# A change to a kernel

A Trainium2 kernel in raw Bass. Each change is traced through the code before it is run; then its result is given, and at the end why.

## The inputs

From the reference program:

~~~python
kernel_name = 'mk_perceiver_d2_seqx_r4_b8f390'
~~~

The reference program's inputs, by name, type and shape:

~~~text
x: float32 [16, 64, 256]
ctx_1024: float32 [16, 1601, 256]
mask_BxS_ik1: int32 [16, 64]
L0_xattn_Wq: float32 [256, 256]
L0_xattn_bq: float32 [256]
L0_xattn_Wk: float32 [256, 256]
L0_xattn_bk: float32 [256]
L0_xattn_Wv: float32 [256, 256]
L0_xattn_bv: float32 [256]
L0_xattn_Wfc: float32 [256, 256]
L0_xattn_bfc: float32 [256]
L0_attn_W_DQ: float32 [128, 16]
L0_attn_W_UQ: float32 [16, 128]
L0_attn_W_DKV: float32 [256, 16]
L0_attn_W_UKV: float32 [32, 256]
L0_attn_W_QR: float32 [64, 16]
L0_attn_W_KR: float32 [64, 16]
L0_attn_W_O: float32 [16, 16]
L0_attn_q_norm_w: float32 [16]
L0_attn_k_norm_w: float32 [16]
L0_ffn_tile_sigs: float32 [8, 32]
L0_ffn_W: float32 [8, 256, 256]
L0_ffn_b: float32 [8, 256]
L1_xattn_Wq: float32 [256, 256]
L1_xattn_bq: float32 [256]
L1_xattn_Wk: float32 [256, 256]
L1_xattn_bk: float32 [256]
L1_xattn_Wv: float32 [256, 256]
L1_xattn_bv: float32 [256]
L1_attn_W_in: float32 [2056, 256]
L1_attn_conv_w: float32 [512, 1, 4]
L1_attn_conv_b: float32 [512]
L1_attn_A_log: float32 [8, 64]
L1_attn_D: float32 [8]
L1_attn_dt_bias: float32 [8]
L1_attn_W_out: float32 [256, 512]
L1_ffn_gate_w: float32 [64, 256]
L1_ffn_gate_bias: float32 [64]
L1_ffn_We_gate: float32 [64, 256, 128]
L1_ffn_We_up: float32 [64, 256, 128]
L1_ffn_We_down: float32 [64, 128, 256]
L1_ffn_Ws_gate: float32 [256, 128]
L1_ffn_Ws_up: float32 [256, 128]
L1_ffn_Ws_down: float32 [128, 256]
~~~

## The kernel

This version passes the check below. Parts that the changes do not touch are left out, as marked.

~~~python
import math
from contextlib import ExitStack
import numpy as np
import concourse.bass as bass
from concourse import mybir
F32 = mybir.dt.float32
I32 = mybir.dt.int32
BF16 = mybir.dt.bfloat16
ALU = mybir.AluOpType
ACT = mybir.ActivationFunctionType
AX = mybir.AxisListType.X
ds = bass.ds
P = 128
B, S, D = 16, 64, 256
T = B * S
NT = T // P
DH = D // P
NK = 1601
KC = NK // P
# ... lines 20 to 27 left out
E, FE = 64, 128
# ... lines 29 to 32 left out
def bc(ap, axis, n):
    shape = list(ap.shape)
    shape.insert(axis, n)
    return ap.unsqueeze(axis).broadcast_to(shape)
def wait(eng, sem, value):
    if isinstance(value, int) and value <= 0:
        return
    eng.wait_ge(sem, value)
def perceiver(nc, a, out):
    with ExitStack() as ctx:
        def sb(name, shape, dt=F32, own=ctx, side="left"):
            return own.enter_context(nc.sbuf_tensor(name, shape, dt, side=side))
        def sem(name, own=ctx):
            return own.enter_context(nc.semaphore(name))
        ps = ctx.enter_context(nc.psum_tensor("ps", [P, 8, 512], F32))
        xt = sb("xt", [P, NT, D])
        xn = sb("xn", [P, NT, D])
        xnT = sb("xnT", [P, DH, T])
        ident = sb("ident", [P, P])
# ... lines 52 to 58 left out
        y_rows = nc.dram_tensor("y_rows", (P * P + T * 8, D), F32).ap()
        s_x = sem("x_loaded")
# ... lines 61 to 65 left out
        s_tr = sem("ln_tile_transposed")
        s_cp = sem("ln_xnT_copied")
        ln_done, ln_groups = [0], [0]
        def plan_norm(*ends):
            r, g0 = ln_done[0], ln_groups[0]
            ln_done[0] += 1
            ln_groups[0] += len(ends)
            return r, g0, tuple(zip((0,) + ends[:-1], ends))
        def norm_stats(p):
            nc.vector.bn_stats(stats[:, ds(p, 1), :].rearrange("p o x -> p (o x)"), xt[:, ds(p, 1), :].rearrange("p o d -> p (o d)"))
        def norm_moments(dve, plan, g, counted=0):
            a_, b_ = plan[2][g]
            for j in range(max(a_, counted), b_):
                nc.vector.bn_stats(stats[:, j, :], xt[:, j, :])
            dve.drain()
            for j in range(a_, b_):
                nc.vector.bn_aggr(mv[:, j, :], stats[:, j, :])
            dve.drain()
            nc.vector.tensor_scalar_add(vare[:, a_:b_], mv[:, a_:b_, 1], 1e-5).then_inc(s_stat, 1)
        def norm_roots(pool, plan, g):
            a_, b_ = plan[2][g]
            pool.wait_ge(s_stat, plan[1] + g + 1)
            nc.gpsimd.tensor_tensor(rstd[:, a_:b_], vare[:, a_:b_], neghalf[:, 0:b_ - a_], ALU.pow).then_inc(s_rstd, 1)
        def norm_apply(dve, plan, g):
            dve.wait_ge(s_rstd, plan[1] + g + 1)
# ... lines 91 to 110 stand in the diff
            def put(self, name, shape, src, dt=F32):
                t = sb("w_" + name, shape, dt, own=self.own, side=self.side)
                self.loads.append((t[:], src, self.s))
                return t
            def plain(self, name, src, dt=F32):
                return self.put(name, list(a[src].shape), a[src], dt)
            def rows(self, name, src):
                n = a[src].shape[0] // P
                return self.put(name, [P, n, a[src].shape[1]], a[src].rearrange("(h p) e -> p h e", h=n))
            def on_all(self, name, src):
                return self.put(name, [P, a[src].shape[0]], a[src].partition_broadcast(P))
# ... lines 122 to 148 stand in the diff
                          a["ctx_T"][ds(q * 4, 4), :, :].rearrange("x p k -> p x k")).then_inc(s[u], 16)
        def load_rows(eng, q, u, ctxN, s):
            eng.dma_start(ctxN[:, u, :, 0:KC, :].rearrange("p b c d -> p b (c d)"),
                          a["ctx_1024"][ds(q * 2, 2), 0:KC * P, :].rearrange("b (p c) d -> p b (c d)", c=KC)
                          ).then_inc(s[u], 16)
            eng.dma_start(ctxN[0:KR, u, :, KC, :],
                          a["ctx_1024"][ds(q * 2, 2), KC * P:NK, :].rearrange("b p d -> p b d")).then_inc(s[u], 16)
# ... lines 156 to 167 stand in the diff
        s_ex = sem("x_exp_done")
        s_pt = sem("x_probs_transposed")
        s_pca = sem("x_probsT_copied_act")
        s_pcv = sem("x_probsT_copied_dve")
        s_pv = sem("x_pv_done")
# ... lines 173 to 187 stand in the diff
            r = x_done[0]
            p0 = r * NT
# ... lines 190 to 254 stand in the diff
            ssum = own("ssum", [P, 2])
            rsum = own("rsum", [P, 2])
            groups = [(0, 4), (4, 8), (8, 12), (12, 13)]
            with nc.Block(no_gpsimd_drain=True) as block:
                def pe_scores(pe, p, u, q):
                    wait(pe, s_qc, (p + p0) + 1)
                    pe.wait_ge(s_ctxT[u], q * 16 + rt + 16)
                    wait(pe, s_ex, (p + p0))
# ... lines 263 to 268 left out
                    mm.then_inc(s_sc, 1)
                def pe_transposes(pe, p, u):
                    pe.wait_ge(s_ex, (p + p0) + 1)
                    for g, (c0, c1) in enumerate(groups):
                        if g < 2:
                            wait(pe, s_pca if g == 0 else s_pcv, 2 * (p + p0))
                        else:
                            pe.wait_ge(s_pca if g == 2 else s_pcv, 2 * (p + p0) + 1)
                        for c in range(c0, c1):
                            k = P if c < KC else KR
                            src = prob[:, u, c:KC * P:KC] if c < KC else prob[:, u, KC * P:NK]
                            mm = pe.transpose(ps[0:k, 4 + g % 2, (c - c0) * P:(c - c0 + 1) * P], src, ident[:])
                        mm.then_inc(s_pt, 1)
                def pe_pv(pe, p, u, q):
                    pe.wait_ge(s_pca, 2 * (p + p0) + 2)
                    pe.wait_ge(s_pcv, 2 * (p + p0) + 2)
                    pe.wait_ge(s_ctx[u], q * 32 + rr + 32)
                    wait(pe, s_un, (p + p0))
                    if not (isinstance(p, int) and p < 2):
                        pe.wait_ge(s_res, p + p0 - 1)
# ... lines 289 to 291 left out
                            mm = pe.matmul(ps[64 * b:64 * b + 64, 6, 0:D], pT[0:k, u, c, 64 * b:64 * b + 64],
                                           ctxN[0:k, u, b, c, :], start=c == 0, stop=c == NC_ - 1)
                    mm.then_inc(s_pv, 1)
# ... lines 295 to 350 stand in the diff
                    step(2, 0, 1, 0)
                    with pe.Fori(1, NT // 2 - 1) as i:
# ... lines 353 to 359 stand in the diff
                    norm_turn(pe, following, 0, 2)
# ... lines 361 to 367 stand in the diff
                    if prep:
                        prep.values(pe)
                    norm_turn(pe, following, 4, 6)
                    if prep:
                        prep.scores(pe)
                    norm_turn(pe, following, 6, NT)
                def vec_max(dve, p, u):
                    dve.wait_ge(s_sc, (p + p0) + 1)
# ... lines 376 to 379 left out
                    nc.vector.tensor_tensor(nb[:, u:u + 1], rowc[:, ds(p, 1)], en[:, u:u + 1], ALU.subtract).then_inc(s_mx, 1)
                def copy_group(eng, op, p, u, g, s):
                    c0, c1 = groups[g]
                    eng.wait_ge(s_pt, 4 * (p + p0) + g + 1)
                    if not (isinstance(p, int) and p < 2):
                        wait(eng, s_pv, (p + p0) - 1)
# ... lines 386 to 388 left out
                def vec_norm(dve, p, u):
                    dve.wait_ge(s_pv, (p + p0) + 1)
                    if not (isinstance(p, int) and p < 2):
                        wait(dve, s_ut, (p + p0) - 1)
# ... lines 393 to 395 left out
                def vec_residual(dve, p):
                    dve.wait_ge(s_omm, p + p0 + 1)
# ... lines 398 to 403 stand in the diff
                        nc.vector.memset(neghalf[:], -0.5)
# ... lines 405 to 437 stand in the diff
                        step(i * 2 + 2, 0)
                    if prep:
                        prep.constants(dve)
# ... lines 441 to 452 left out
                def act_exp(act, p, u):
                    act.wait_ge(s_mx, (p + p0) + 1)
                    if not (isinstance(p, int) and p < 2):
                        wait(act, s_pt, 4 * (p + p0) - 4)
                        wait(act, s_un, (p + p0) - 1)
                    nc.scalar.activation(prob[:, u, :], ps[:, 0:4, :].rearrange("p a n -> p (a n)")[:, 0:NK], ACT.Exp,
                                         bias=nb[:, u:u + 1], scale=1.0 / 16, accum_out=ssum[:, u:u + 1]).then_inc(s_ex, 1)
# ... lines 460 to 500 stand in the diff
                    norm_copies(act, following, 6, NT)
                @block.gpsimd
# ... lines 503 to 521 stand in the diff
                    norm_roots(pool, following, 1)
                @block.sync
                def _(sp):
                    def step(p, u, last=False):
                        if not last:
                            sp.wait_ge(s_sc, (p + p0) + 1)
                            load_columns(sp, p + 2, u, ctxT, s_ctxT)
                        if not (isinstance(p, int) and p < 1):
                            sp.wait_ge(s_pv, (p + p0))
# ... lines 531 to 540 left out
        def weights_latent(st):
            W = Weights(st, sem("latent_weights_loaded"))
# ... lines 543 to 553 left out
        def latent_preparation(w, st, sem):
# ... lines 555 to 663 left out
        def latent_and_ffn(w, prep, x1, sem):
# ... lines 665 to 675 left out
            def latent_attention():
                st = ExitStack()
                own = lambda name, shape, dt=F32: sb("la_" + name, shape, dt, own=st)
                HT = T // 2
# ... lines 680 to 850 left out
                with nc.Block(no_gpsimd_drain=True) as block:
# ... lines 852 to 861 left out
                    def _(pe):
                        def scores(j):
# ... lines 864 to 873 left out
                            mm.then_inc(s_sc, 1)
# ... lines 875 to 902 left out
                    def _(dve):
                        def soft(j):
                            u = j % 2
                            dve.wait_ge(s_sc, j + 1)
# ... lines 907 to 912 left out
                        def norm(j):
# ... lines 914 to 919 left out
                            nc.vector.tensor_tensor(av[:, u, :, :], o[:, :, 0:HD0], bc(rden[:, u, :], 2, HD0), ALU.mult).then_inc(s_nm, 1)
# ... lines 921 to 936 left out
                    def _(act):
                        for j in range(NT):
# ... lines 939 to 944 left out
                            for g in range(2):
                                act.wait_ge(s_pt, 2 * j + g + 1)
                                nc.scalar.copy(pT[:, u, 4 * g:4 * g + 4, :],
# ... lines 948 to 954 stand in the diff
                yo = sb("ffn_rows", [P, 4, 2, D], F32, own=st)
                yt = xn
                s_wd = sem("ffn_weights_placed_dve")
                s_wa = sem("ffn_weights_placed_act")
                s_wp = sem("ffn_weights_placed_pool")
                s_mm = sem("ffn_product")
                s_bias = sem("ffn_bias_added")
                s_yo = [sem("ffn_rows_copied_act"), sem("ffn_rows_copied_dve")]
# ... lines 963 to 968 left out
                with nc.Block(no_gpsimd_drain=True) as block:
                    def digits_of(eng, u):
                        return eng.value_load(choice[0:1, u // 2:u // 2 + 1], min_val=0, max_val=8 ** 8 - 1)
                    def place(eng, op, u, digits, which, s):
                        wait(eng, s_mm, u - RING + 1)
                        for g in which:
                            t = (digits >> (3 * (4 * (u % 2) + g))) & 7
                            op(wp[:, u % RING, g, :, :], wf[:, ds(t * DH, DH), :]).then_inc(s, 1)
# ... lines 977 to 991 left out
                    def _(pool):
                        pool.wait_ge(s_fw, n_fw)
                        for u in range(0, 16, 2):
# ... lines 995 to 997 left out
                            nc.gpsimd.tensor_tensor(xt[:, u // 2, :], xt[:, u // 2, :], fbias[:], ALU.add).then_inc(s_bias, 1)
                    @block.tensor
                    def _(pe):
                        pe.matmul(ps[:, 7, 0:D], sel[:].rearrange("t b s -> t (b s)"), fb[:], start=True, stop=True).then_inc(s_fb, 1)
                        for u in range(16):
                            pe.wait_ge(s_wd, 2 * u + 2)
                            pe.wait_ge(s_wa, sum(len(by_act(x)) for x in range(u + 1)))
                            pe.wait_ge(s_wp, sum(len(by_pool(x)) for x in range(u + 1)))
                            for h in range(DH):
                                for g in range(4):
                                    s0 = (4 * u + g) % (S // 2)
# ... lines 1009 to 1014 stand in the diff
                            act.wait_ge(s_yo[0], 2 * q + 2)
                            act.wait_ge(s_yo[1], 2 * q + 2)
# ... lines 1017 to 1021 left out
                        for u in range(16):
# ... lines 1023 to 1025 left out
                            if u in (4, 8):
                                take(act, nc.scalar.copy, u // 2 - 2, s_yo[0])
                            if u == 10:
                                move(0)
# ... lines 1030 to 1035 stand in the diff
                        dve.wait_ge(s_fb, 1)
                        nc.vector.tensor_copy(fbias[:], ps[:, 7, 0:D]).then_inc(s_fbc, 1)
                        for u in range(16):
                            if u % 2 == 0:
                                digits = digits_of(dve, u)
                            place(dve, nc.vector.tensor_copy, u, digits, (0, 2), s_wd)
                            if u in (6, 10):
# ... lines 1043 to 1058 stand in the diff
                     cw=W.plain("cw", "L1_attn_conv"), cb=W.plain("cb", "L1_attn_conv_b"), al=W.plain("al", "L1_attn_A_log"),
                     dcol=W.put("dcol", [P, CI], a["L1_attn_D2"][0].partition_broadcast(P)),
                     dcol2=W.put("dcol2", [P, CI], a["L1_attn_D2"][1].partition_broadcast(P)),
                     dtb=W.on_all("dtb", "L1_attn_dt_bias"), c_sel=W.plain("c_sel", "c_segments"), c_lvl=W.plain("c_lvl", "c_levels"))
            w["loaded"], w["loads"] = W.s, 16 * len(W.loads)
            return w, W.loads
        def state_space(w, w_moe, sync_first):
            st = ExitStack()
# ... lines 1067 to 1069 left out
            s_w, n_w = w["loaded"], w["loads"]
# ... lines 1071 to 1082 left out
            PC = 4 * S
# ... lines 1084 to 1109 left out
            s_sc = sem("ss_segments_copied")
# ... lines 1111 to 1525 left out
        def experts(w):
# ... lines 1527 to 1564 left out
            tiles = own("tiles", [P, E])
# ... lines 1566 to 1875 left out
            with nc.Block(no_gpsimd_drain=True) as block:
# ... lines 1877 to 2026 left out
                def _(sp):
# ... lines 2028 to 2037 left out
                    first = whole_fours(sp)
                    second = halves_fours(sp)
# ... lines 2040 to 2056 left out
            with nc.Block(no_gpsimd_drain=True) as block:
                @block.sync
                def _(sp):
# ... lines 2060 to 2062 left out
                    for j in range(NT):
                        src = y_rows[P * P + j * 8 * P:P * P + (j + 1) * 8 * P, :].rearrange("(p k) d -> p (k d)", k=8)
                        if j < NT - 1:
                            sp.dma_start(yg[:, j, :], src).then_inc(s_yg[j], 16)
                        else:
                            sp.dma_start(yg[:, j, 0:4 * D], src[:, 0:4 * D]).then_inc(s_yg[j], 16)
                            sp.dma_start(yg[:, j, 4 * D:8 * D], src[:, 4 * D:8 * D]).then_inc(s_yl2, 16)
# ... lines 2070 to 2081 left out
                def _(act):
                    for j in range(1, NT, 2):
                        for k in range(8):
                            ins = nc.scalar.activation(diag[:, j // 2, k, :], ident[:], ACT.Copy, scale=w8[:, j, k:k + 1])
                        ins.then_inc(s_dg, 1)
                    for j in range(NT):
                        act.wait_ge(s_ya, j + 1)
                        act.dma_start(out.rearrange("(j b) s d -> j (b s) d", b=2)[j], xt[:, j, :]).then_inc(s_out, 16)
                    act.wait_ge(s_out, 16 * NT)
                @block.vector
                def _(dve):
                    for j in range(NT):
                        if j % 2 == 0:
                            dve.wait_ge(s_yg[j], 16)
                            y = yg[:, j, :].rearrange("p (k d) -> p k d", k=8)
                            for k in range(8):
                                ins = nc.vector.scalar_tensor_tensor(xt[:, j, :], y[:, k, :], w8[:, j, k:k + 1], xt[:, j, :], ALU.mult, ALU.add)
                                dve.drain()
                        else:
                            dve.wait_ge(s_ws, j // 2 + 1)
                            ins = nc.vector.tensor_tensor(xt[:, j, :], xt[:, j, :], ps[:, j // 2, 0:D], ALU.add)
                        ins.then_inc(s_ya, 1)
            st.close()
        lat = ExitStack()
        w_la, loads_la = weights_latent(lat)
        used, signals = [], ExitStack()
        def passing(name):
            used.append(signals.enter_context(nc.semaphore(name)))
            return used[-1]
# ... lines 2111 to 2121 stand in the diff
            load_columns(sp, 1, 1, bufs0[1], s_ctxT)
            load_rows(sp, 1, 1, bufs0[0], s_ctx)
        cross_attention("x0", w_x0, True, bufs0, x0_first, lambda sp: issue(sp, loads_la), prep)
        x0.close()
        x1 = ExitStack()
        def x1_memory():
            bufs1 = context_buffers("x1", x1)
            w_x1, loads_x1 = weights_x1(x1)
            def first(sp):
                issue(sp, loads_x1)
                load_columns(sp, 0, 0, bufs1[1], s_ctxT)
                load_rows(sp, 0, 0, bufs1[0], s_ctx)
            def second(sp):
# ... lines 2135 to 2141 stand in the diff
        def x1_second(sp):
# ... lines 2143 to 2149 stand in the diff
        w_moe, loads_moe = weights_moe(moe)
        state_space(w_mix, w_moe, lambda sp: issue(sp, loads_moe))
        mix.close()
        experts(w_moe)
        moe.close()
def _constants():
# ... lines 2156 to 2168 left out
    for l in range(LV):
        w = 32 >> l
        mid = tc // (2 * w) * 2 * w + w - 1
        right = tc > mid
# ... lines 2173 to 2243 left out
~~~

## The check

Each version is built for the chip and then run in the instruction-level simulator with its race detector on. The run must end, and the outputs must be finite and agree with the reference within bounds. A version can fail by a data race, a semaphore race, a deadlock, NaN or inf, wrong values, a read of memory that it has not written, or a refusal by the build. The simulator fills memory that was never written with NaN and refuses most reads of bytes that still belong to an earlier tile.

## Change 1, to the kernel above

~~~diff
--- before.py
+++ after.py
@@ -91,20 +91,22 @@
             for j in range(*plan[2][g]):
                 nc.vector.tensor_scalar(xn[:, j, :], xt[:, j, :], mv[:, j, 0:1], rstd[:, j:j + 1],
                                         ALU.subtract, ALU.mult).then_inc(s_xn, 1)
-        def norm_turn(pe, plan, j0, j1):
+        def norm_turn(pe, plan, j0, j1, place=None):
             r = plan[0]
             for j in range(j0, j1):
                 pe.wait_ge(s_xn, r * NT + j + 1)
-                wait(pe, s_cp, r * NT + j - 3 if j > 3 else 0)
+                wait(pe, s_cp, r * NT + j - 3 if j > 3 and not place else 0)
+                bank, col = place(j) if place else (j % 4, 0)
                 for h in range(DH):
-                    mm = pe.transpose(ps[:, j % 4, h * P:(h + 1) * P], xn[:, j, h * P:(h + 1) * P], ident[:])
+                    mm = pe.transpose(ps[:, bank, col + h * P:col + (h + 1) * P], xn[:, j, h * P:(h + 1) * P], ident[:])
                 mm.then_inc(s_tr, 1)
-        def norm_copies(act, plan, j0, j1):
+        def norm_copies(act, plan, j0, j1, place=None):
             r = plan[0]
             for j in range(j0, j1):
-                act.wait_ge(s_tr, r * NT + j + 1)
+                act.wait_ge(s_tr, r * NT + (j | 1 if place else j) + 1)
+                bank, col = place(j) if place else (j % 4, 0)
                 nc.scalar.copy(xnT[:, :, j * P:(j + 1) * P],
-                               ps[:, j % 4, 0:D].rearrange("p (h t) -> p h t", h=DH)).then_inc(s_cp, 1)
+                               ps[:, bank, col:col + D].rearrange("p (h t) -> p h t", h=DH)).then_inc(s_cp, 1)
         class Weights:
             def __init__(self, own, s, side="left"):
                 self.own, self.s, self.loads, self.side = own, s, [], side
@@ -122,27 +124,75 @@
         def issue(eng, loads):
             for dst, src, s in loads:
                 eng.dma_start(dst, src).then_inc(s, 16)
+        def joined_weights(l, w, r, banks, st, side):
+            wq, wk, bq, bk = (w[k] for k in ("wq", "wk", "bq", "bk"))
+            b_turn, b_joined, b_small = banks
+            class joined:
+                turned = sb(l + "turned", [P, DH, D], own=st, side=side)
+                small = sb(l + "joined_biases", [P, D + 3], own=st, side=side)
+                def pe_turn(pe, src, bank):
+                    for h in range(DH):
+                        for g in range(DH):
+                            mm = pe.transpose(ps[:, bank, g * D + h * P:g * D + (h + 1) * P], src[:, h, g * P:(g + 1) * P], ident[:])
+                    mm.then_inc(s_wt, 1)
+                def pe_join(pe, right, bank):
+                    for h in range(DH):
+                        for g in range(DH):
+                            mm = pe.matmul(ps[:, bank, h * D:(h + 1) * D], joined.turned[:, g, h * P:(h + 1) * P], right[:, g, :],
+                                           start=g == 0, stop=g == DH - 1)
+                    mm.then_inc(s_wp, 1)
+                def pe_queries(pe):
+                    pe.wait_ge(w["loaded"], w["loads"])
+                    joined.pe_turn(pe, wq, b_turn)
+                    for e in range(DH):
+                        for g in range(DH):
+                            pe.matmul(ps[:, b_small, D + 1 + e:D + 2 + e], wk[:, g, e * P:(e + 1) * P], bq[:, g:g + 1],
+                                      start=g == 0, stop=g == DH - 1)
+                    pe.wait_ge(s_wf, 2 * r + 1)
+                    joined.pe_join(pe, wk, b_joined)
+                def pe_constants(pe):
+                    for g in range(DH):
+                        pe.matmul(ps[:, b_small, 0:D], bk[:, g:g + 1].broadcast_to([P, P]), joined.turned[:, g, :],
+                                  start=g == 0, stop=g == DH - 1)
+                    for g in range(DH):
+                        mm = pe.matmul(ps[:, b_small, D:D + 1], bq[:, g:g + 1].broadcast_to([P, P]), bk[:, g:g + 1],
+                                       start=g == 0, stop=g == DH - 1)
+                    mm.then_inc(s_wp, 1)
+                def act_queries(act):
+                    act.wait_ge(s_wt, 2 * r + 1)
+                    nc.scalar.copy(joined.turned[:].rearrange("p h d -> p (h d)"), ps[:, b_turn, :]).then_inc(s_wf, 1)
+                    act.wait_ge(s_wp, 4 * r + 1)
+                    nc.scalar.copy(joined.small[:, D + 1:D + 3], ps[:, b_small, D + 1:D + 3])
+                    nc.scalar.copy(wq[:].rearrange("p h d -> p (h d)"), ps[:, b_joined, :]).then_inc(s_wc, 1)
+                def act_constants(act):
+                    act.wait_ge(s_wp, 4 * r + 2)
+                    nc.scalar.copy(joined.small[:, 0:D + 1], ps[:, b_small, 0:D + 1]).then_inc(s_wc, 1)
+            return joined
         def weights_x0(st):
             W = Weights(st, sem("x0_query_weights_loaded"))
             W2 = Weights(st, sem("x0_weights_loaded"))
-            w = dict(wq=W.rows("x0_wqT", "L0_xattn_WqT"), bq=W.plain("x0_bq", "L0_xattn_bq"),
-                     wk=W.rows("x0_wk", "L0_xattn_Wk"), bk=W.plain("x0_bk", "L0_xattn_bk"),
-                     maski=W.put("maski", [P, T], a["mask_BxS_ik1"].rearrange("b s -> (b s)").partition_broadcast(P), I32),
-                     maskci=W.plain("maskci", "mask_col", I32),
+            W1 = Weights(st, sem("x0_masks_loaded"))
+            w = dict(wq=W.rows("x0_wqT", "L0_xattn_WqT"), wk=W.rows("x0_wk", "L0_xattn_Wk"),
+                     bq=W.plain("x0_bq", "L0_xattn_bq"), bk=W.plain("x0_bk", "L0_xattn_bk"),
+                     maskci=W1.plain("maskci", "mask_col", I32),
+                     maski=W1.put("maski", [P, T], a["mask_BxS_ik1"].rearrange("b s -> (b s)").partition_broadcast(P), I32),
                      wv=W2.rows("x0_wvT", "L0_xattn_WvT"), wfc=W2.rows("x0_wfcT", "L0_xattn_WfcT"),
                      bv=W2.plain("x0_bv", "L0_xattn_bv"), bout=W2.on_all("x0_bfc", "L0_xattn_bfc"))
             w["maskf"] = w["maski"][:].bitcast(F32)
             w["maskcf"] = w["maskci"][:].bitcast(F32)
             w["negc"] = sb("negc", [P, NT], own=st)
             w["loaded"], w["loads"] = W.s, 16 * len(W.loads)
+            w["loaded1"], w["loads1"] = W1.s, 16 * len(W1.loads)
             w["loaded2"], w["loads2"] = W2.s, 16 * len(W2.loads)
-            return w, W.loads, W2.loads
+            w["joined"] = joined_weights("x0", w, 0, (4, 5, 6), st, "left")
+            return w, W.loads, W1.loads, W2.loads
         def weights_x1(st):
             W = Weights(st, sem("x1_weights_loaded"), "right")
             w = dict(wq=W.rows("x1_wq", "L1_xattn_Wq"), wk=W.rows("x1_wkT", "L1_xattn_WkT"), wv=W.rows("x1_wv", "L1_xattn_Wv"),
                      bq=W.plain("x1_bq", "L1_xattn_bq"), bk=W.plain("x1_bk", "L1_xattn_bk"), bv=None,
                      bout=W.on_all("x1_bv", "L1_xattn_bv"))
             w["loaded"], w["loads"] = w["loaded2"], w["loads2"] = W.s, 16 * len(W.loads)
+            w["joined"] = joined_weights("x1", w, 1, (0, 1, 2), st, "right")
             return w, W.loads
         def load_columns(eng, q, u, ctxT, s):
             eng.dma_start(ctxT[:, u, :, :, :].rearrange("p b h k -> p (b h) k"),
@@ -156,12 +206,13 @@
         s_ctx = [sem(f"ctx_rows_loaded{u}") for u in range(2)]
         s_ctxT = [sem(f"ctx_cols_loaded{u}") for u in range(2)]
         x_done = [0]
-        s_qmm = sem("x_q_product")
-        s_q = sem("x_q_ready")
+        s_wt = sem("x_weight_turned")
+        s_wf = sem("x_weight_copied")
+        s_wp = sem("x_weight_product")
+        s_wc = sem("x_joined_weight_ready")
+        s_bo = sem("x0_out_bias_ready")
         s_q2mm = sem("x_qk_product")
-        s_qb = sem("x_q_dot_bk")
         s_q2 = sem("x_qk_ready")
-        s_rc = sem("x_constants_ready")
         s_qc = sem("x_qcur_ready")
         s_sc = sem("x_scores_done")
         s_mx = sem("x_max_taken")
@@ -173,15 +224,13 @@
         s_un = sem("x_u_normalised")
         s_ut = sem("x_u_transposed")
         s_uc = sem("x_uT_copied")
-        s_vmm = sem("x_v_product")
-        s_v = sem("x_v_ready")
         s_omm = sem("x_out_product")
         s_res = sem("x_residual_added")
         s_bias = sem("x_out_bias_added")
         def context_buffers(l, own):
             return (sb(l + "ctxN", [P, 2, 2, NC_, D], own=own, side="right"),
                     sb(l + "ctxT", [P, 2, 2, DH, NK], own=own, side="right"))
-        def cross_attention(l, weights, masked, bufs, sync_first, sync_second, prep=None):
+        def cross_attention(l, weights, masked, bufs, sync_first, sync_second, prep=None, arrive=None):
             st = ExitStack()
             rt = x_done[0] * 16 * (NT // 2)
             rr = x_done[0] * 32 * (NT // 2)
@@ -190,65 +239,47 @@
             x_done[0] += 1
             ctxN, ctxT = bufs
             w = weights
-            plan, following = plan_norm(4, 8), plan_norm(6, 8)
+            plan, following = plan_norm(2, NT), plan_norm(6, NT)
             lr = plan[0]
             own = lambda name, shape, dt=F32: sb(l + name, shape, dt, own=st)
             wq, wk, wv, bq, bk, bv = (w[k] for k in ("wq", "wk", "wv", "bq", "bk", "bv"))
             s_w = w["loaded"]
-            QT = xn[:].rearrange("p j d -> p (j d)").rearrange("p (h t) -> p h t", h=DH)
-            Q2T = xnT
+            joined = w["joined"]
+            turned, small = joined.turned, joined.small
+            Q2 = own("Q2", [P, NT, DH, P])
             rowc = own("rowc", [P, NT])
-            def pe_queries(pe, n, banks):
+            def late_place(j):
+                return (4, 6, 7)[j // 2 - 1], j % 2 * D
+            first, second, third = (0, 2), (2, 4), (4, 8)
+            def pe_queries(pe, tiles, place, apart=True):
+                t0, t1 = tiles
                 for e in range(DH):
+                    bank, col = place[e]
                     for h in range(DH):
-                        mm = pe.matmul(ps[:, banks[e], :], wq[:, h, e * P:(e + 1) * P], xnT[:, h, n * 512:(n + 1) * 512],
+                        mm = pe.matmul(ps[:, bank, col:col + (t1 - t0) * P], wq[:, h, e * P:(e + 1) * P], xnT[:, h, t0 * P:t1 * P],
                                        start=h == 0, stop=h == DH - 1)
-                    mm.then_inc(s_qmm, 1)
-            def pe_carried(pe, n, banks):
-                pe.wait_ge(s_q, 4 * r + 2 * n + 2)
+                    if apart or e == DH - 1:
+                        mm.then_inc(s_q2mm, 1)
+            def vec_queries(dve, tiles, place, counts):
+                t0, t1 = tiles
                 for e in range(DH):
-                    for h in range(DH):
-                        mm = pe.matmul(ps[:, banks[e], :], wk[:, h, e * P:(e + 1) * P], QT[:, h, n * 512:(n + 1) * 512],
-                                       start=h == 0, stop=h == DH - 1)
-                    mm.then_inc(s_q2mm, 1)
-            def pe_constants(pe, n, bank):
-                for j in range(4):
-                    for h in range(DH):
-                        mm = pe.matmul(ps[:, bank, j:j + 1], QT[:, h, (4 * n + j) * P:(4 * n + j + 1) * P], bk[:, h:h + 1],
-                                       start=h == 0, stop=h == DH - 1)
-                mm.then_inc(s_qb, 1)
-            def act_queries(act, n, banks):
-                for e in range(DH):
-                    act.wait_ge(s_qmm, 4 * r + 2 * n + e + 1)
-                    nc.scalar.activation(QT[:, e, n * 512:(n + 1) * 512], ps[:, banks[e], :], ACT.Identity,
-                                         bias=bq[:, e:e + 1]).then_inc(s_q, 1)
-            def vec_carried(dve, n, banks):
-                for e in range(DH):
-                    dve.wait_ge(s_q2mm, 4 * r + 2 * n + e + 1)
-                    dst = Q2T[:, e, n * 512:(n + 1) * 512]
+                    bank, col = place[e]
+                    dve.wait_ge(s_q2mm, 5 * r + counts[e])
+                    dst = Q2[:, t0:t1, e, :]
+                    src = ps[:, bank, col:col + (t1 - t0) * P].rearrange("p (j t) -> p j t", j=t1 - t0)
                     if masked:
-                        ins = nc.vector.tensor_tensor(dst, ps[:, banks[e], :], w["maskf"][:, n * 512:(n + 1) * 512], ALU.mult)
+                        ins = nc.vector.scalar_tensor_tensor(dst, src, small[:, D + 1 + e:D + 2 + e],
+                                                             w["maskf"][:, t0 * P:t1 * P].rearrange("p (j t) -> p j t", j=t1 - t0),
+                                                             ALU.add, ALU.mult)
                     else:
-                        ins = nc.vector.tensor_copy(dst, ps[:, banks[e], :])
+                        ins = nc.vector.tensor_scalar(dst, src, small[:, D + 1 + e:D + 2 + e], None, ALU.add)
                     ins.then_inc(s_q2, 1)
-            def vec_constants(dve, n, bank):
-                dve.wait_ge(s_qb, 2 * r + n + 1)
-                tiles = slice(4 * n, 4 * n + 4)
-                if masked:
-                    nc.vector.scalar_tensor_tensor(rowc[:, tiles], ps[:, bank, 0:4], 1.0 / 16, w["maskcf"][:, tiles],
-                                                   ALU.mult, ALU.mult).then_inc(s_rc, 1)
-                    dve.drain()
-                    nc.vector.tensor_tensor(rowc[:, tiles], rowc[:, tiles], w["negc"][:, tiles], ALU.add)
-                    dve.drain()
-                else:
-                    nc.vector.tensor_scalar(rowc[:, tiles], ps[:, bank, 0:4], 1.0 / 16, None, ALU.mult).then_inc(s_rc, 1)
-                    dve.drain()
+            place_first, place_second, place_third = ((4, 0), (5, 0)), ((5, 0), (5, D)), ((4, 0), (5, 0))
             qcur = own("qcur", [P, 2, DH, P])
             prob = own("prob", [P, 2, NK])
             pT = own("pT", [P, 2, NC_, P])
             un = own("un", [P, 2, D])
             UT = own("UT", [P, 2, DH, P])
-            vT = own("vT", [P, 2, DH, P])
             mx = own("mx", [P, 2])
             en = own("en", [P, 2])
             nb = own("nb", [P, 2])
@@ -295,56 +326,61 @@
                 def pe_ut(pe, p, u):
                     pe.wait_ge(s_un, (p + p0) + 1)
                     wait(pe, s_uc, (p + p0))
-                    if masked:
-                        wait(pe, s_v, p)
                     for h in range(DH):
                         mm = pe.transpose(ps[:, 7, h * P:(h + 1) * P], un[:, u, h * P:(h + 1) * P], ident[:])
                     mm.then_inc(s_ut, 1)
-                def pe_v(pe, p, u):
-                    if masked:
-                        if isinstance(p, int) and p == 0:
-                            pe.wait_ge(w["loaded2"], w["loads2"])
-                        pe.wait_ge(s_uc, p + 1)
-                        for e in range(DH):
-                            for h in range(DH):
-                                mm = pe.matmul(ps[:, 7, D + e * P:D + (e + 1) * P], wv[:, h, e * P:(e + 1) * P], UT[:, u, h, :],
-                                               start=h == 0, stop=h == DH - 1)
-                        mm.then_inc(s_vmm, 1)
                 def pe_out(pe, p, u):
-                    if masked:
-                        pe.wait_ge(s_v, p + 1)
-                    else:
-                        pe.wait_ge(s_uc, p + p0 + 1)
-                    src, ww = (vT, w["wfc"]) if masked else (UT, wv)
+                    pe.wait_ge(s_uc, p + p0 + 1)
                     for h in range(DH):
-                        mm = pe.matmul(ps[:, 6, D:2 * D], src[:, u, h, :], ww[:, h, :], start=h == 0, stop=h == DH - 1)
+                        mm = pe.matmul(ps[:, 6, D:2 * D], UT[:, u, h, :], wv[:, h, :], start=h == 0, stop=h == DH - 1)
                     mm.then_inc(s_omm, 1)
+                def pe_join_values(pe):
+                    pe.wait_ge(s_wf, 2)
+                    for g in range(DH):
+                        mm = pe.matmul(ps[:, 6, 0:D], bv[:, g:g + 1].broadcast_to([P, P]), w["wfc"][:, g, :], start=g == 0, stop=g == DH - 1)
+                    mm.then_inc(s_wp, 1)
+                    pe.wait_ge(s_uc, 1)
+                    joined.pe_join(pe, w["wfc"], 7)
+                    pe.wait_ge(s_bo, 1)
                 @block.tensor
                 def _(pe):
                     if r == 0:
                         pe.wait_ge(s_const, 16)
-                    norm_turn(pe, plan, 0, NT)
-                    pe.wait_ge(s_w, w["loads"])
-                    pe.wait_ge(s_cp, lr * NT + NT)
-                    pe_queries(pe, 0, (0, 1))
-                    pe_carried(pe, 0, (4, 5))
-                    pe_constants(pe, 0, 2)
-                    pe.wait_ge(s_rc, 2 * r + 1)
+                    if masked:
+                        joined.pe_queries(pe)
+                    norm_turn(pe, plan, 0, 2)
+                    pe.wait_ge(s_wc, 3 * r + 1)
+                    pe.wait_ge(s_cp, lr * NT + 2)
+                    pe_queries(pe, first, place_first)
+                    if masked:
+                        joined.pe_constants(pe)
                     pe_scores(pe, 0, 0, 0)
-                    pe_queries(pe, 1, (6, 7))
+                    norm_turn(pe, plan, 2, 4, late_place)
+                    pe.wait_ge(s_wc, 3 * r + 2)
+                    norm_turn(pe, plan, 4, NT, late_place)
+                    pe.wait_ge(s_cp, lr * NT + 4)
+                    pe_queries(pe, second, place_second, False)
+                    pe.wait_ge(s_q2, 6 * r + 4)
                     pe_transposes(pe, 0, 0)
-                    pe_carried(pe, 1, (6, 7))
-                    pe.wait_ge(s_q2, 4 * r + 4)
-                    pe_constants(pe, 1, 7)
                     def step(p, u, q, qb):
                         pe_scores(pe, p, u, q)
-                        if not (isinstance(p, int) and p < 2):
-                            pe_v(pe, p - 2, u)
+                        if isinstance(p, int) and p == 1:
+                            pe.wait_ge(s_pca, 2 * p0 + 2)
+                            pe.wait_ge(s_pcv, 2 * p0 + 2)
+                            pe.wait_ge(s_cp, lr * NT + NT)
+                            pe_queries(pe, third, place_third)
+                        if masked and isinstance(p, int) and p == 2:
+                            pe_join_values(pe)
                         pe_pv(pe, p - 1, 1 - u, qb)
+                        if isinstance(p, int) and p == 1:
+                            pe.wait_ge(s_q2, 6 * r + 6)
                         pe_transposes(pe, p, u)
-                        if isinstance(p, int) and p == 1:
-                            pe.wait_ge(s_rc, 2 * r + 2)
+                        if masked and isinstance(p, int) and p == 2:
+                            pe.wait_ge(s_wc, 3)
                         pe_ut(pe, p - 1, 1 - u)
+                        if masked and isinstance(p, int) and p == 1:
+                            pe.wait_ge(w["loaded2"], w["loads2"])
+                            joined.pe_turn(pe, wv, 6)
                         if not (isinstance(p, int) and p < 2):
                             pe_out(pe, p - 2, u)
                     step(1, 1, 0, 0)
@@ -353,7 +389,6 @@
                         step(i * 2 + 1, 1, i, i)
                         step(i * 2 + 2, 0, i + 1, i)
                     step(NT - 1, 1, NT // 2 - 1, NT // 2 - 1)
-                    pe_v(pe, NT - 2, 0)
                     pe_pv(pe, NT - 1, 1, NT // 2 - 1)
                     if prep:
                         prep.composites(pe)
@@ -361,7 +396,6 @@
                     pe_ut(pe, NT - 1, 1)
                     pe_out(pe, NT - 2, 0)
                     norm_turn(pe, following, 2, 3)
-                    pe_v(pe, NT - 1, 1)
                     norm_turn(pe, following, 3, 4)
                     pe.wait_ge(s_res, p0 + NT - 1)
                     pe_out(pe, NT - 1, 1)
@@ -398,6 +432,20 @@
                     nc.vector.tensor_tensor(xt[:, ds(p, 1), :], xt[:, ds(p, 1), :], ps[:, 6:7, D:2 * D], ALU.add).then_inc(s_res, 1)
                     dve.drain()
                     norm_stats(p)
+                def vec_constants(dve, t0, t1):
+                    scratch = prob[:, 1, 0:(t1 - t0) * D].rearrange("p (j d) -> p j d", d=D)
+                    dve.wait_ge(s_wc, 3 * r + 2)
+                    nc.vector.tensor_tensor(scratch, xn[:, t0:t1, :], bc(small[:, 0:D], 1, t1 - t0), ALU.mult)
+                    dve.drain()
+                    nc.vector.tensor_reduce(rowc[:, t0:t1], scratch, AX, ALU.add)
+                    dve.drain()
+                    nc.vector.tensor_scalar(rowc[:, t0:t1], rowc[:, t0:t1], small[:, D:D + 1], 1.0 / 16, ALU.add, ALU.mult)
+                    dve.drain()
+                    if masked:
+                        nc.vector.tensor_tensor(rowc[:, t0:t1], rowc[:, t0:t1], w["maskcf"][:, t0:t1], ALU.mult)
+                        dve.drain()
+                        nc.vector.tensor_tensor(rowc[:, t0:t1], rowc[:, t0:t1], w["negc"][:, t0:t1], ALU.add)
+                        dve.drain()
                 @block.vector
                 def _(dve):
                     if r == 0:
@@ -405,33 +453,47 @@
                         dve.drain()
                     if r == 0:
                         dve.wait_ge(s_x, 16)
+                    def come(j0, j1):
+                        if arrive:
+                            arrive(dve, j0, j1)
+                    come(0, 2)
                     norm_moments(dve, plan, 0)
-                    norm_moments(dve, plan, 1)
+                    come(2, 5)
                     norm_apply(dve, plan, 0)
-                    norm_apply(dve, plan, 1)
-                    dve.wait_ge(s_w, w["loads"])
+                    come(5, NT)
                     if masked:
+                        dve.wait_ge(w["loaded1"], w["loads1"])
                         nc.vector.tensor_copy(w["maskf"], w["maski"][:])
                         nc.vector.tensor_copy(w["maskcf"], w["maskci"][:])
                         dve.drain()
                         nc.vector.tensor_scalar(w["negc"][:], w["maskcf"], -NEG, NEG, ALU.mult, ALU.add)
-                        dve.drain()
-                    vec_carried(dve, 0, (4, 5))
-                    vec_constants(dve, 0, 2)
+                    for j in range(2, 5):
+                        norm_stats(j)
+                    dve.wait_ge(s_wc, 3 * r + 1)
+                    vec_queries(dve, first, place_first, (1, 2))
+                    norm_moments(dve, plan, 1, 5)
+                    vec_constants(dve, *first)
+                    norm_apply(dve, plan, 1)
                     vec_max(dve, 0, 0)
+                    vec_queries(dve, second, place_second, (3, 3))
                     copy_group(dve, nc.vector.tensor_copy, 0, 0, 1, s_pcv)
                     copy_group(dve, nc.vector.tensor_copy, 0, 0, 3, s_pcv)
-                    vec_carried(dve, 1, (6, 7))
-                    vec_constants(dve, 1, 7)
+                    vec_constants(dve, 2, NT)
                     def step(p, u):
+                        if masked and isinstance(p, int) and p == 2:
+                            dve.wait_ge(s_wp, 3)
+                            nc.vector.tensor_tensor(w["bout"][:], w["bout"][:], ps[:, 6, 0:D], ALU.add).then_inc(s_bo, 1)
                         vec_max(dve, p, u)
+                        if isinstance(p, int) and p == 1:
+                            vec_queries(dve, third, place_third, (4, 5))
                         vec_norm(dve, p - 1, 1 - u)
                         copy_group(dve, nc.vector.tensor_copy, p, u, 1, s_pcv)
                         copy_group(dve, nc.vector.tensor_copy, p, u, 3, s_pcv)
+                        if isinstance(p, int) and p == 2:
+                            dve.wait_ge(s_bias, NT * r + NT)
                         if not (isinstance(p, int) and p < 2):
                             vec_residual(dve, p - 2)
                     step(1, 1)
-                    dve.wait_ge(s_bias, NT * r + NT)
                     step(2, 0)
                     with dve.Fori(1, NT // 2 - 1) as i:
                         step(i * 2 + 1, 1)
@@ -460,41 +522,36 @@
                 def act_ut(act, p, u):
                     act.wait_ge(s_ut, p + p0 + 1)
                     nc.scalar.copy(UT[:, u, :, :], ps[:, 7, 0:D].rearrange("p (h t) -> p h t", h=DH)).then_inc(s_uc, 1)
-                def act_v(act, p, u):
-                    if masked:
-                        if isinstance(p, int) and p == 0:
-                            act.wait_ge(w["loaded2"], w["loads2"])
-                        act.wait_ge(s_vmm, p + 1)
-                        for e in range(DH):
-                            ins = nc.scalar.activation(vT[:, u, e, :], ps[:, 7, D + e * P:D + (e + 1) * P], ACT.Identity,
-                                                       bias=bv[:, e:e + 1])
-                        ins.then_inc(s_v, 1)
                 @block.scalar
                 def _(act):
-                    norm_copies(act, plan, 0, NT)
-                    act.wait_ge(s_w, w["loads"])
-                    act_queries(act, 0, (0, 1))
+                    if masked:
+                        joined.act_queries(act)
+                    norm_copies(act, plan, 0, 2)
+                    if masked:
+                        joined.act_constants(act)
+                    norm_copies(act, plan, 2, 4, late_place)
                     act_exp(act, 0, 0)
-                    act_queries(act, 1, (6, 7))
                     copy_group(act, nc.scalar.copy, 0, 0, 0, s_pca)
                     copy_group(act, nc.scalar.copy, 0, 0, 2, s_pca)
+                    norm_copies(act, plan, 4, NT, late_place)
                     def step(p, u):
                         act_exp(act, p, u)
-                        if not (isinstance(p, int) and p < 2):
-                            act_v(act, p - 2, u)
+                        if masked and isinstance(p, int) and p == 2:
+                            act.wait_ge(s_wp, 4)
+                            nc.scalar.copy(wv[:].rearrange("p h d -> p (h d)"), ps[:, 7, :]).then_inc(s_wc, 1)
                         copy_group(act, nc.scalar.copy, p, u, 0, s_pca)
                         copy_group(act, nc.scalar.copy, p, u, 2, s_pca)
                         act_ut(act, p - 1, 1 - u)
                     step(1, 1)
+                    if masked:
+                        act.wait_ge(s_wt, 2)
+                        nc.scalar.copy(turned[:].rearrange("p h d -> p (h d)"), ps[:, 6, :]).then_inc(s_wf, 1)
                     step(2, 0)
                     with act.Fori(1, NT // 2 - 1) as i:
                         step(i * 2 + 1, 1)
                         step(i * 2 + 2, 0)
                     step(NT - 1, 1)
-                    act_v(act, NT - 2, 0)
                     act_ut(act, NT - 1, 1)
-                    act_v(act, NT - 1, 1)
-                    act.wait_ge(s_qc, p0 + NT)
                     norm_copies(act, following, 0, 6)
                     if prep:
                         prep.keep_scores(act)
@@ -503,19 +560,24 @@
                 def _(pool):
                     def load_q(p, u):
                         if not (isinstance(p, int) and p < 2):
-                            wait(pool, s_sc, (p + p0) - 1)
-                        nc.gpsimd.tensor_copy(qcur[:, u, :, :], Q2T[:, :, ds(p * P, P)]).then_inc(s_qc, 1)
+                            pool.wait_ge(s_sc, (p + p0) - 1)
+                        nc.gpsimd.tensor_copy(qcur[:, u, :, :], Q2[:, ds(p, 1), :, :].rearrange("p o h t -> p (o h) t")).then_inc(s_qc, 1)
                     norm_roots(pool, plan, 0)
-                    norm_roots(pool, plan, 1)
-                    pool.wait_ge(s_q2, 4 * r + 2)
+                    pool.wait_ge(s_q2, 6 * r + 2)
                     load_q(0, 0)
                     load_q(1, 1)
+                    norm_roots(pool, plan, 1)
+                    pool.wait_ge(s_q2, 6 * r + 4)
+                    load_q(2, 0)
+                    load_q(3, 1)
                     pool.wait_ge(w["loaded2"], w["loads2"])
+                    if masked:
+                        pool.wait_ge(s_bo, 1)
                     pool.wait_ge(s_xn, lr * NT + NT)
                     for j in range(NT):
                         nc.gpsimd.tensor_tensor(xt[:, j, :], xt[:, j, :], w["bout"][:], ALU.add).then_inc(s_bias, 1)
-                    pool.wait_ge(s_q2, 4 * r + 4)
-                    with pool.Fori(1, NT // 2) as i:
+                    pool.wait_ge(s_q2, 6 * r + 6)
+                    with pool.Fori(2, NT // 2) as i:
                         load_q(i * 2, 0)
                         load_q(i * 2 + 1, 1)
                     norm_roots(pool, following, 0)
@@ -948,7 +1010,7 @@
                                                ps[:, 4 + g, :].rearrange("p (i t) -> p i t", i=4)).then_inc(s_pc, 1)
                         norm_copies(act, following, 0, NT)
                 st.close()
-            def routed_ffn(first, second):
+            def routed_ffn(first, second, joined):
                 st = ExitStack()
                 RING = 3
                 wp = sb("ffn_position_weights", [P, RING, 4, DH, D], F32, own=st)
@@ -1009,6 +1071,10 @@
                                     mm = pe.matmul(ps[32 * g:32 * g + 32, u // 2, (u % 2) * D:(u % 2 + 1) * D], xnT[:, h, s0:T:S // 2],
                                                    wp[:, u % RING, g, h, :], start=h == 0, stop=h == DH - 1)
                             mm.then_inc(s_mm, 1)
+                        pe.wait_ge(s_yo[0], 2)
+                        pe.wait_ge(s_yo[1], 1)
+                        joined.pe_queries(pe)
+                        joined.pe_constants(pe)
                     @block.scalar
                     def _(act):
                         def move(q):
@@ -1030,6 +1096,8 @@
                         take(act, nc.scalar.copy, 4, s_yo[0])
                         take(act, nc.scalar.copy, 6, s_yo[0])
                         move(1)
+                        joined.act_queries(act)
+                        joined.act_constants(act)
                     @block.vector
                     def _(dve):
                         dve.wait_ge(s_fw, n_fw)
@@ -1043,16 +1111,20 @@
                                 take(dve, nc.vector.tensor_copy, u // 2 - 2, s_yo[1])
                         take(dve, nc.vector.tensor_copy, 5, s_yo[1])
                         take(dve, nc.vector.tensor_copy, 7, s_yo[1])
+                st.close()
+                def arrive(dve, j0, j1):
+                    if j0 == 0:
                         dve.wait_ge(s_yt, 4 * 16)
-                        for j in range(NT):
-                            dve.wait_ge(s_bias, j + 1)
-                            nc.vector.tensor_tensor(xt[:, j, :], xt[:, j, :], yt[:, j, :], ALU.add)
-                st.close()
+                        dve.wait_ge(s_bias, NT)
+                    for j in range(j0, j1):
+                        nc.vector.tensor_tensor(xt[:, j, :], xt[:, j, :], yt[:, j, :], ALU.add)
+                    dve.drain()
+                return arrive
             latent_attention()
             ctx_x1, w_x1, first, second = x1()
-            routed_ffn(first, second)
+            arrive = routed_ffn(first, second, w_x1["joined"])
             st.close()
-            return ctx_x1, w_x1
+            return ctx_x1, w_x1, arrive
         def weights_mixer(st):
             W = Weights(st, sem("mixer_weights_loaded"))
             w = dict(win=W.rows("win", "L1_attn_W_inT"), wdt=W.rows("wdt", "L1_attn_W_dtT"), wout=W.rows("wout", "L1_attn_W_outT"),
@@ -2111,11 +2183,12 @@
         prep = latent_preparation(w_la, lat, passing)
         x0 = ExitStack()
         bufs0 = context_buffers("x0", x0)
-        w_x0, loads_x0, loads_x0_out = weights_x0(x0)
+        w_x0, loads_x0, loads_x0_masks, loads_x0_out = weights_x0(x0)
         def x0_first(sp):
-            sp.dma_start(xt[:], a["x"].rearrange("(j b) s d -> (b s) j d", b=2)).then_inc(s_x, 16)
             sp.dma_start(ident[:], a["c_ident"]).then_inc(s_const, 16)
             issue(sp, loads_x0)
+            sp.dma_start(xt[:], a["x"].rearrange("(j b) s d -> (b s) j d", b=2)).then_inc(s_x, 16)
+            issue(sp, loads_x0_masks)
             load_columns(sp, 0, 0, bufs0[1], s_ctxT)
             load_rows(sp, 0, 0, bufs0[0], s_ctx)
             issue(sp, loads_x0_out)
@@ -2135,7 +2208,7 @@
                 load_columns(sp, 1, 1, bufs1[1], s_ctxT)
                 load_rows(sp, 1, 1, bufs1[0], s_ctx)
             return bufs1, w_x1, first, second
-        bufs1, w_x1 = latent_and_ffn(w_la, prep, x1_memory, passing)
+        bufs1, w_x1, arrive = latent_and_ffn(w_la, prep, x1_memory, passing)
         lat.close()
         mix = ExitStack()
         w_mix, loads_mix = weights_mixer(mix)
@@ -2143,7 +2216,7 @@
             issue(sp, loads_mix)
             for s in used:
                 sp.sem_clear(s)
-        cross_attention("x1", w_x1, False, bufs1, lambda sp: None, x1_second)
+        cross_attention("x1", w_x1, False, bufs1, lambda sp: None, x1_second, arrive=arrive)
         x1.close()
         signals.close()
         moe = ExitStack()
~~~

### Trace

1. The diff in order.
- `norm_turn`/`norm_copies`: optional `place(j)` gives bank and column, drops the s_cp wait, and rounds the s_tr wait up to a pair.
- `joined_weights`: `turned`, `small`, s_wt/s_wf/s_wp/s_wc; banks (4,5,6) for x0, (0,1,2) for x1.
- `weights_x0`/`weights_x1`: masks get their own semaphore.
- `cross_attention`: `Q2` replaces the xn/xnT aliases, vT goes, plan (2,8), queries in three parts, value join, new constants, `arrive`.
- `routed_ffn`: joins x1 weights on banks 0-2; the yt addition moves to the next block.
- Load order and callers.

2. Algebra of the join. `turned[:, g, h*P..]` is the transpose of `wq[:, h, gP..]`, so it is [out, in]. `pe_join` sums turned^T @ wk over g, giving [in, e], and 2*256 columns fill one bank. The old path was wk applied to (wq applied to xnT plus bq). The new one is the product, plus wk^T bq in small D+1+e. The scalar q·bk becomes xn·(Wq bk)+bq·bk, from small 0:D and D. Scaling by 1/16, mask and negc follow in the old order. For values, (U Wv + bv)Wfc becomes U(Wv Wfc) with bv Wfc added to `bout`. The values agree.

3. Counts. s_wt: x0 1 (wq), 2 (wv); x1 3 = 2r+1. s_wf: 1, 2, 3. s_wp: 1, 2, 3 (bias), 4 (join), then 5, 6 = 4r+1, 4r+2. s_wc: 1, 2, 3, then 4, 5 = 3r+1, 3r+2. s_q2mm per call: 2+1+2 = 5, waits (1,2), (3,3), (4,5). s_q2: 6 per call, waits 2, 4, 6. All match.

4. Does the first query product overwrite a live bank? For x0, bank 4 held the turned weights, copied before s_wf; bank 5 held the joined weight, copied before `s_wc >= 1`. PE waits for that. `pe_constants` rewrites bank 6 after the same wait, and ACT's copy of small D+1 precedes the wq copy on its FIFO queue. Closed.

5. Late tiles without an s_cp wait. Tiles 2,3 go to bank 4 columns 0 and 256. `pe_scores(0)` waits s_qc 1, the pool copy follows s_q2 2, so DVE has read banks 4 and 5. Tiles 4,5 go to bank 6 after `s_wc >= 3r+2`, tiles 6,7 to bank 7. ACT waits `(j | 1)+1`: tile 2 needs s_tr 4, tile 6 needs 8, so PE is not writing the bank while ACT reads it. The second product goes to bank 5; transposes of tile 0 follow s_cp 4 and s_q2 4. The third fills 4 and 5 after both pca and pcv reach 2 and s_cp 8; transposes of 1 wait s_q2 6. The s_cp 8 wait also frees banks 6 and 7 for pv(0) and ut(0).

6. First-trip cycle check. DVE: queries first, moments 1, constants (s_wc 2), apply 1, max 0, queries second, copies. Apply 1 needs pool roots 1, which follow load_q 0 and 1, needing only s_q2 2. PE turns 2..8 after s_xn; ACT copies 2,3 then exp 0 then probability copies then tiles 4..8. Of ACT's tile copies PE needs only s_cp 4 before transposing 0. Pool load_q(2) waits score count 1, load_q(3) waits 2; score 1 needs only s_qc 2. No cycle.

7. Value join. Step 1: ut(0) waits s_un 1, so bank 6 is read; then wv turns into bank 6 and ACT copies it after its step 1. Step 2 on PE: s_wf 2, bias into bank 6, s_wp 3, s_uc 1 frees bank 7, join into 7, s_wp 4, wait s_bo 1, then pv(1). DVE waits s_wp 3 first and increments s_bo. ACT exp(2) needs s_mx 3, independent of the join, then copies to wv; PE waits s_wc 3 before ut(1) reuses bank 7 and before out(0). Pool adds bout after s_bo; DVE waits s_bias only after copying groups. No cycle.

8. Scratch and aliases. `prob[:,1]` holds 6*256 = 1536 of 1601 words; exp(1) waits s_mx 2, after the constants on DVE. xn tiles 2..7 are visible, since s_q2mm 3 follows PE's wait on s_xn 8. Statistics: 2,3,4 by `norm_stats`, 5,6,7 by `counted=5`. The dropped s_qc wait before following copies guarded xnT as Q2T; pool now reads Q2. Without vT, UT[u] is rewritten after ut(p), which PE issues after out(p-2); matmuls complete in order.

9. FFN. Takes at u=4,8 on ACT cover banks 0 and 2, at u=6 on DVE bank 1. PE waits s_yo[0] 2 and s_yo[1] 1, exactly banks 0-2. ACT reaches `act_queries` after move(1), which depends on takes, not on the join.

10. `arrive` waits s_yt 64 and s_bias 8 in the x1 block, while yo was released by `st.close()`. Could a new tensor overwrite yo during the DMA? Left-side compute writers (Q2, qcur, prob) depend on DVE after `come(0, 2)`. yt is xn: apply 0 writes tiles 0,1 only, already consumed; tiles 2..7 are added before apply 1.

11. `x1_second` loads mixer weights and clears every `passing` semaphore, s_yt possibly included. Does the clear follow DVE's wait? The call sits in left-out lines. The printed `step` of SP waits s_sc, which follows scores 0 and therefore DVE's wait; a call after any such step is ordered. The deciding line is not printed.

12. Operands. `scalar_tensor_tensor` takes one PSUM tensor, an SBUF mask and an SBUF pointer; legal. Broadcast bk as stationary has step 0 and stays inside its tensor. Space: x0 gains Q2 8192 + 2048 + 1036 - 2048 bytes; the total cannot be formed.

13. Forecast: the ordering holds everywhere printed. The riskiest new access is the s_yt wait moved across the block against SP's clear, closed only if `x1_second` comes after an SP step with its s_sc wait; a semaphore race would be the first failure otherwise. A pass is expected.

Verdict before the run: it passes the check (chance of passing: 77 in 100).

### Result

The version failed with a data race.

~~~text
PsumBankConflict: PSUM bank conflict (core 0): Activation READ(ps) and the earlier PE WRITE(ps) both use PSUM bank 2, partitions 0-31, and nothing orders them: the earlier instruction is PE instruction #1131 and engine Activation is only synchronized with PE instructions through #1127.
Prior Instruction I-2614 :  PE Matmult out=[dt.float32@ps_set+1280:[[4096, 128], [1, 1]]] in=[dt.float32@w_x1_bk_set+1:[[2, 128], [1, 1]], dt.float32@w_x1_bq_set+1:[[2, 128], [0, 128]]] start_tensor_calc=False stop_tensor_calc=True tile_size=(128, 128) tile_position=(0, 0)  update:S[x_weight_product]++1
Current Instruction I-3040 : ACT TensorCopy wait:S[x_weight_product]>=5 out=[dt.float32@x1joined_biases_set+257:[[259, 128], [1, 2]]] in=[dt.float32@ps_set+1281:[[4096, 128], [1, 2]]] 
Prior Instruction Traceback:
  File
~~~

## Trying a fix

The message sets PE #1131, the last product of `pe_constants` (`bq` against `bk`, column 256 of bank 2, start partition 0), against ACT's copy of columns 257 and 258, whose own wait is `x_weight_product` >= 5. ACT knows PE only through #1127, the last product of `pe_join`; the four constant products follow it. For x1 the small bank is 2, and `routed_ffn` calls `joined.pe_queries(pe)` and `joined.pe_constants(pe)` back to back, so PE rewrites bank 2 while `act_queries` may be reading it. Disjoint columns do not help within a bank. Step 4 found the order only for x0, where `pe.wait_ge(s_wc, 3 * r + 1)` stands between the calls. The x1 path needs that same wait. Placed at the head of `pe_constants`, it covers both callers. The traceback is cut.

~~~diff
--- before.py
+++ after.py
@@ -152,4 +152,5 @@
                     joined.pe_join(pe, wk, b_joined)
                 def pe_constants(pe):
+                    pe.wait_ge(s_wc, 3 * r + 1)
                     for g in range(DH):
                         pe.matmul(ps[:, b_small, 0:D], bk[:, g:g + 1].broadcast_to([P, P]), joined.turned[:, g, :],
~~~

For x1 the wait is for 4. ACT reaches that count with the `wq` copy, which follows the small copy in its queue, so bank 2 has been read before PE writes it. That copy needs only `s_wf` and `s_wp` 5, both before the wait, so no cycle forms; x0 already waits for 1. No count or space changes. The remaining risk is a later fault in the x1 block, mainly `s_yt` against the clears in `x1_second`; a pass is more likely. Chance of passing: 77 in 100.

The patched version passed the check.

The run confirms that the added wait closes the overlap; the patched version was not run on a chip. It cures the fault and keeps the change. It waits slightly past need: `s_wc` rises after the `wq` copy, which PE could otherwise overlap, and x0 repeats its caller's wait. A wait between the two calls in `routed_ffn` would also serve. The forecast's "needs only `s_wf` and `s_wp` 5" is false: `act_queries` waits for `s_wt` 3 and `s_wp` 5; PE waits for `s_wf`.

## Why change 1 failed

The deciding rule, in the message and the Trainium skill's PSUM page, is that two engines need an order per bank and quadrant. Before the change `routed_ffn` had no join, and the constants went to bank 2 only after `pe.wait_ge(s_cp, lr * NT + NT)`, when ACT had read the bank.

A chip is exposed too: if the accesses coincide, the PSUM page gives `PSUM_COLLISION` and mostly wrong data for the reader.

The trace in hindsight. Step 9 is the miss. It checked that banks 0-2 are free before `joined.pe_queries(pe)` and that ACT reaches `act_queries`, but never followed PE into the next line, `joined.pe_constants(pe)`.

Step 4 had found the exact hazard for x0, but the wait that closes it stands in `cross_attention`, outside the helper, and the x0 closure was assumed to carry over. Writing out each caller's sequence between its two `s_wp` increments (1 and 2 at x0, 5 and 6 at x1) would have shown it.

Step 3 recounted thresholds correctly, but matching counts do not show that PE waits for the reader. Step 13's "the ordering holds everywhere printed" is therefore false. Two statements about waits are also too strong, though neither bears on this failure. Step 6 says that score 1 needs only `s_qc` 2, but `pe_scores` also waits for `s_ctxT[1]` and for `s_ex` 1. Step 7 calls `s_mx` 3 independent of the join, but DVE's `step(2, 0)` waits for `s_wp` 3, the bias product of `pe_join_values`, before `vec_max`. Neither wait closes a cycle. Step 11 raised a possible second fault in the `s_yt` clear. The patched version leaves those lines unchanged and passed, so the check found no fault there.

To carry over. When a helper pair is called from two places, trace each caller's waits separately, and for every matmul into a PSUM bank find what orders it after the last ScalarE or VectorE access, read or write, to that bank in the same 32-partition quadrants, even where the columns are disjoint.
